# A change to a kernel

A Trainium2 kernel in raw Bass. Each change is traced through the code before it is run; then its result is given, and at the end why.

## The inputs

The reference program's inputs, by name, type and shape:

~~~text
x: float32 [64, 128, 256]
ctx_1024: float32 [64, 128, 256]
mask_BxSxS2_ff1: float32 [64, 128, 128]
g_xattn: float32 [1]
g_ffn: float32 [1]
L0_xattn_Wq: float32 [256, 256]
L0_xattn_bq: float32 [256]
L0_xattn_Wk: float32 [256, 256]
L0_xattn_bk: float32 [256]
L0_xattn_Wv: float32 [256, 256]
L0_xattn_bv: float32 [256]
L0_xattn_Wo: float32 [256, 256]
L0_xattn_bo: float32 [256]
L0_ffn_gate_w: float32 [8, 256]
L0_ffn_w_gate: float32 [8, 1024, 256]
L0_ffn_w_up: float32 [8, 1024, 256]
L0_ffn_w_down: float32 [8, 256, 1024]
~~~

## The kernel

This version passes the check below. Parts that the changes do not touch are left out, as marked.

~~~python
from contextlib import ExitStack
import concourse.bass as bass
from concourse import mybir
F32 = mybir.dt.float32
F32R = mybir.dt.float32r
F16 = mybir.dt.float16
BF16 = mybir.dt.bfloat16
ALU = mybir.AluOpType
ACT = mybir.ActivationFunctionType
AXX = mybir.AxisListType.X
B, S, D = 64, 128, 256
H, DH = 16, 16
E, FF, K = 8, 1024, 32
P = 128
DC = D // P
FC = FF // P
GB = 4
G = B // GB
T = GB * S
HU = 4
UB = H // HU
U = GB * UB
HC = P // DH
VP = 3 * DH
# ... lines 25 to 30 left out
class Chain:
    def __init__(self, eng, sem, base=0):
        self.eng, self.sem, self.base, self.n = eng, sem, base, 0
    def mark(self, ins):
        self.n += 1
        ins.then_inc(self.sem, 1)
    def settle(self):
        self.eng.wait_ge(self.sem, self.base + self.n)
    def link(self, ins):
        self.mark(ins)
        self.settle()
class Room:
    def __init__(self, nc, ctx, tag):
        self.nc, self.ctx, self.tag = nc, ctx, tag
    def sb(self, name, shape, dt):
        return self.ctx.enter_context(self.nc.sbuf_tensor(f"{self.tag}_{name}", shape, dt))
    def ps(self, name, shape, dt):
        return self.ctx.enter_context(self.nc.psum_tensor(f"{self.tag}_{name}", shape, dt))
    def sem(self, name):
        return self.ctx.enter_context(self.nc.semaphore(f"{self.tag}_{name}"))
def raw(ap):
    return ap.bitcast(F32)
def constants(nc, keep, a):
    c = {
        "id32": keep.sb("id32", [P, P], F32),
        "id16": keep.sb("id16", [P, P], F16),
# ... lines 57 to 63 left out
    with ExitStack() as ctx:
# ... lines 65 to 69 left out
        def _(sp):
# ... lines 71 to 73 left out
        def _(act):
# ... lines 75 to 77 left out
        def _(pool):
            chain = Chain(pool, pool_link)
# ... lines 80 to 85 left out
            for name in ("id32", "id16", "idb"):
                chain.mark(nc.gpsimd.affine_select(out=c[name][:], in_=c[name][:], compare_op=ALU.not_equal, fill=1.0,
                                                   base=0, pattern=[[-1, P]], channel_multiplier=1))
            for half in range(DC):
                v = c["own"][:, half, :, :]
                for sign, base in ((1, K * EC * half), (-1, K - 1 - K * EC * half)):
                    chain.link(nc.gpsimd.affine_select(out=v, in_=v, compare_op=ALU.is_ge, fill=0.0, base=base,
# ... lines 93 to 99 stand in the diff
        WN = ("q", "k", "v", "o")
        wraw = r.sb("wraw", [P, DC, D], F32)
        whi = {n: r.sb(f"w{n}hi", [P, DC, D], F32R) for n in WN}
        wlo = {n: r.sb(f"w{n}lo", [P, DC, D], F32R) for n in WN}
        gateT = r.sb("gateT", [P, DC, E], F32)
        bqk = r.sb("bqk", [P, 2, DC], F32)
        bvo = r.sb("bvo", [P, 2, D], F32)
        minus_half = r.sb("minus_half", [P, GB], F32)
        after = r.sb("after", [P, 4], F32)
        eps = r.sb("eps", [P, GB], F32)
        x_in = r.sb("x_in", [P, GB, D], F32)
        x_res = r.sb("x_res", [P, GB, D], F32)
# ... lines 112 to 118 stand in the diff
        rstd = r.sb("rstd", [P, 2, GB], F32)
        xn = r.sb("xn", [P, GB, D], F32)
        xnhi = r.sb("xnhi", [P, DC, T], F32R)
        xnlo = r.sb("xnlo", [P, DC, T], F32R)
        qhi = r.sb("qhi", [P, 2, DC, T], F32R)
        qlo = r.sb("qlo", [P, 2, DC, T], F32R)
        kk = r.sb("kk", [P, 2, DC, T], F32R)
        kb = [r.sb(f"kb{i}", [P, 2, DC, HC, 2 * S], F32R) for i in range(2)]
        v32 = r.sb("v32", [P, 2, D], F32)
        vr = r.sb("vr", [P, 2, D], F32)
# ... lines 129 to 137 stand in the diff
        on = r.sb("on", [P, 2, GB, D], F32)
# ... lines 139 to 145 stand in the diff
        lsum = r.sb("lsum", [P, GB], F32)
        score_ps = [r.ps(f"score{i}", [P, HU, S], F32) for i in range(2)]
        pT_ps = [r.ps(f"pT_ps{i}", [P, 2, HU, S], F16) for i in range(2)]
        o_ps = [r.ps(f"o_ps{i}", [P, 512], F32) for i in range(2)]
        m_ps = [r.ps(f"m_ps{i}", [P, 512], F32) for i in range(2)]
        w_loaded, w_split, w_link = r.sem("w_loaded"), r.sem("w_split"), r.sem("w_link")
        w_hi = r.sem("w_hi")
        const_loaded, bias_ready = r.sem("const_loaded"), r.sem("bias_ready")
# ... lines 154 to 166 stand in the diff
        pT_out = [r.sem("pT_out_even"), r.sem("pT_out_odd")]
        o_read, on_ready = r.sem("o_read"), r.sem("on_ready")
        oT_full, ohi_ready, o_split = r.sem("oT_full"), r.sem("ohi_ready"), r.sem("o_split")
        wo_full, x2_ready, stats2_ready, rstd2_ready, xln_ready = (
            r.sem(n) for n in ("wo_full", "x2_ready", "stats2_ready", "rstd2_ready", "xln_ready"))
        xres_biased = r.sem("xres_biased")
        xlnT_full, xlnT_out, lg_full, lg_out, lgx_ready, aff_ready = (
            r.sem(n) for n in ("xlnT_full", "xlnT_out", "lg_full", "lg_out", "lgx_ready", "aff_ready"))
        x2_stored, xln_stored = r.sem("x2_stored"), r.sem("xln_stored")
        x_v = a["x"].rearrange("(g b) p d -> g p b d", b=GB)
        y_v = a["ctxT"].rearrange("(c p) (g t) -> g p c t", p=P, t=T)
        mask_v = a["mask"].rearrange("(g b) q k -> g q b k", b=GB)
# ... lines 179 to 195 stand in the diff
            for n, name in enumerate(WN):
                if n:
                    sp.wait_ge(w_split, n)
                sp.dma_start(wraw[:], a[f"w{name}T"].rearrange("(c p) n -> p c n", p=P)).then_inc(w_loaded, 16)
            sp.dma_start(gateT[:], a["gateT"].rearrange("(c p) n -> p c n", p=P)).then_inc(const_loaded, 16)
            with nc.allow_non_contiguous_dma(reason="bias columns, once"):
                sp.dma_start(bqk[:, 0, :], a["bq"].rearrange("(c p) -> p c", p=P)).then_inc(const_loaded, 16)
# ... lines 203 to 235 stand in the diff
            sp.wait_ge(xln_stored, 16 * G)
        @block.gpsimd
        def _(pool):
# ... lines 239 to 242 left out
            pool.wait_ge(rstd_link, 1)
            pool.wait_ge(bias_ready, 1)
            def rsqrt(n, ready, done, base):
# ... lines 246 to 273 stand in the diff
            pe.wait_ge(w_split, 4)
            pe.wait_ge(const_loaded, 80)
            def three(out, whi_, wlo_, xhi_, xlo_, first, last):
# ... lines 277 to 285 stand in the diff
                    pair, t = b // 2, slice((b % 2) * S, (b % 2 + 1) * S)
                    u = (g - 1) * U + s
                    if s == 0:
                        pe.wait_ge(q_split, g * 2)
                    if s % (U // 2) == 0:
                        pe.wait_ge(k_spread[pair], g * 16 * 2 * HC)
                    if not isinstance(g, int) or g > 1 or s >= 2:
                        pe.wait_ge(negs_ready, u - 1)
                    q1 = qhi[:, old, ch, b * S:(b + 1) * S]
                    q2 = qlo[:, old, ch, b * S:(b + 1) * S]
# ... lines 296 to 339 stand in the diff
                                                           on[:, par, b, ch * P:(ch + 1) * P], c["id32"][:])
                            last.then_inc(oT_full, 1)
                    if has_c and C_WO <= s < C_WO + GB:
                        b = s - C_WO
                        if b == 0:
                            pe.wait_ge(o_split, (g - 1) * 2)
                        t = slice(b * S, (b + 1) * S)
# ... lines 347 to 349 left out
                        if b % 2:
                            last.then_inc(wo_full, 1)
                    if has_c and s == C_LNT:
                        pe.wait_ge(xln_ready, g - 1)
# ... lines 354 to 358 left out
                    if has_c and s == C_LG:
                        pe.wait_ge(xlnT_out, (g - 1) * 2)
                        for b in range(GB):
                            for ch in range(DC):
                                last = nc.tensor.matmul(m_ps[0][:, b * E:(b + 1) * E], xlnT[:, ch, b * S:(b + 1) * S],
                                                        gateT[:, ch, :], start=(ch == 0), stop=(ch == DC - 1))
# ... lines 365 to 375 stand in the diff
                                                           xn[:, b, ch * P:(ch + 1) * P], c["id32"][:])
                            last.then_inc(xnT_full, 1)
                    if has_a and s in (A_Q, A_K):
                        name, hi, lo, full = ("q", xnhi, xnlo, q_full) if s == A_Q else ("k", yhi, ylo, k_full)
                        if s == A_Q:
                            pe.wait_ge(xn_split, (g + 1) * 2)
                        else:
                            pe.wait_ge(y_split, (g + 1) * 2)
                            pe.wait_ge(yhi_ready, g + 1)
# ... lines 385 to 391 left out
                    if has_a and A_V <= s < A_V + GB:
                        b = s - A_V
                        if b == 0:
                            pe.wait_ge(k_split, (g + 1) * 2)
# ... lines 396 to 399 left out
                        if b % 2:
                            last.then_inc(v_full, 1)
            steps(pe, step)
        @block.scalar
        def _(act):
            for n, name in enumerate(WN):
# ... lines 406 to 444 stand in the diff
                        nc.scalar.activation(lgx[:], lg[:], ACT.Exp).then_inc(lg_out, 1)
# ... lines 446 to 459 stand in the diff
                        for ch in range(DC):
                            act.wait_ge(k_full, g * 2 + ch + 1)
                            if not isinstance(g, int) or g > 0:
                                for pair in range(2):
# ... lines 464 to 469 stand in the diff
            for n, name in enumerate(WN):
                dve.wait_ge(w_hi, n + 1)
                nc.vector.scalar_tensor_tensor(out=wlo[name][:], in0=wraw[:], scalar=-0.25 if name == "q" else 1.0,
                                               in1=whi[name][:], op0=ALU.mult, op1=ALU.subtract).then_inc(w_split, 1)
            dve.wait_ge(const_loaded, 80)
            nc.vector.tensor_scalar(bvo[:, 1, :], bvo[:, 1, :], c["tg"][:, 0:1], None, ALU.mult).then_inc(w_link, 1)
            nc.vector.tensor_scalar(bqk[:, 0, :], bqk[:, 0, :], -0.25, None, ALU.mult).then_inc(w_link, 1)
            dve.wait_ge(w_link, 2)
            nc.vector.tensor_copy(after[:, 0:2], bqk[:, 0, :]).then_inc(bias_ready, 1)
            def norm(x_tile, out, n, chain, ready, rstd_done, count, done):
                for b in range(GB):
                    chain.mark(nc.vector.bn_stats(stats[:, n, b, :], x_tile[:, b, :]))
                chain.settle()
                nc.vector.tensor_copy(after[:, 2 + n:3 + n], stats[:, n, 0, 0:1])
                for b in range(GB):
                    last = nc.vector.bn_aggr(mv[:, n, b, :], stats[:, n, b, :])
                last.then_inc(ready, 1)
            def normalise(x_tile, out, n, rstd_done, count, done):
                dve.wait_ge(rstd_done, count)
                for b in range(GB):
# ... lines 490 to 517 stand in the diff
                            last = nc.vector.tensor_tensor_reduce(
# ... lines 519 to 552 stand in the diff
                            nc.vector.tensor_tensor(olo[:, ch, :], m_ps[ch][:], ohi[:, ch, :], ALU.subtract).then_inc(o_split, 1)
                    if has_c and s in (C_WO + 1, C_WO + 3):
                        n = (s - C_WO) // 2
# ... lines 556 to 562 stand in the diff
                            in1=x_res[:, 2 * n:2 * n + 2, :], op0=ALU.mult, op1=ALU.add).then_inc(x2_ready, 1)
                    if has_c and s == C_WO + 3:
                        dve.wait_ge(x2_ready, (g - 1) * 2)
                        norm(x2, xln, 1, Chain(dve, ln2_link, (g - 2) * GB), stats2_ready, None, None, None)
                    if has_c and s == C_WO + 4:
                        if not isinstance(g, int) or g > 2:
                            dve.wait_ge(xln_stored, (g - 2) * 16)
                            dve.wait_ge(xlnT_full, (g - 2) * 2)
                        normalise(x2, xln, 1, rstd2_ready, g - 1, xln_ready)
                    if has_c and s == C_LG:
                        chain = Chain(dve, soft_link, (g - 2) * 5)
                        dve.wait_ge(lg_full, g - 1)
                        l3 = m_ps[0][:, 0:GB * E].rearrange("p (b e) -> p b e", e=E)
                        chain.link(nc.vector.tensor_reduce(lmax[:], l3, AXX, ALU.max))
                        nc.vector.tensor_tensor(lg[:], l3, lmax[:].unsqueeze(2).to_broadcast([P, GB, E]),
                                                ALU.subtract).then_inc(lgx_ready, 1)
                        dve.wait_ge(lg_out, g - 1)
# ... lines 580 to 584 left out
                    if has_a and s == A_XT:
                        for ch in range(DC):
                            dve.wait_ge(xnhi_ready, g * 2 + ch + 1)
                            nc.vector.tensor_tensor(xnlo[:, ch, :], m_ps[ch][:], xnhi[:, ch, :], ALU.subtract).then_inc(xn_split, 1)
                    if has_a and s == A_Q:
                        for ch in range(DC):
                            dve.wait_ge(qhi_ready, g * 2 + ch + 1)
                            nc.vector.scalar_tensor_tensor(out=qlo[:, par, ch, :], in0=m_ps[ch][:], scalar=bqk[:, 0, ch:ch + 1],
                                                           in1=qhi[:, par, ch, :], op0=ALU.add, op1=ALU.subtract).then_inc(q_split, 1)
                    if has_a and s == A_K:
                        for ch in range(DC):
                            dve.wait_ge(khi_ready, g * 2 + ch + 1)
                            nc.vector.scalar_tensor_tensor(out=kk[:, 1, ch, :], in0=m_ps[ch][:], scalar=bqk[:, 1, ch:ch + 1],
# ... lines 598 to 613 stand in the diff
        r = Room(nc, ctx, "g")
        work = r.sb("work", [P, RT, S], F32)
        top = r.sb("top", [P, RT, 8], F32)
        sel = r.sb("sel", [P, RT, S], F32)
        ones = r.sb("ones", [P, S], F32)
        rank = r.sb("rank", [P, RT, S], F32)
# ... lines 620 to 635 left out
        link, tr_full, pos_full, pos_out, aff_split = (r.sem(n) for n in ("link", "tr_full", "pos_full", "pos_out", "aff_split"))
        rank_ready = r.sem("rank_ready")
        x_loaded = [r.sem("x_loaded0"), r.sem("x_loaded1")]
# ... lines 639 to 642 left out
        xln_v = xln_dram.rearrange("(g b) p d -> g p b d", b=GB)
# ... lines 644 to 653 left out
        def _(sp):
            def load(g, par):
                sp.dma_start(xg[:, par], xln_v[g]).then_inc(x_loaded[par], 16)
            load(0, 0)
            load(1, 1)
            def step(g, par):
                sp.wait_ge(ghi_ready, (g + 1) * 4)
                sp.wait_ge(glo_ready, (g + 1) * 4)
                for x, t in ((0, ghi), (1, glo)):
                    for ch in range(DC):
                        dst = rows_dram[x, ch, g].rearrange("e p n -> p e n")
                        sp.dma_start(dst, raw(t[:, par, ch]).rearrange("p e b k -> p e (b k)")).then_inc(stored[par], 16)
# ... lines 666 to 678 left out
        def _(pe):
# ... lines 680 to 686 left out
            def step(g, par):
                pe.wait_ge(hot_ready, g + 1)
                pe.wait_ge(xlo_ready, g + 1)
                for ch in range(DC):
                    for n in range(2):
                        bank = x_ps[ch * 2 + n]
# ... lines 693 to 718 left out
        def _(act):
            def step(g, par):
                act.wait_ge(x_loaded[par], (g - par) * 8 + 16)
                if not isinstance(g, int) or g > 0:
                    act.wait_ge(x_full, g * 4)
                nc.scalar.activation(xhi[:], xg[:, par], ACT.Copy).then_inc(xhi_ready, 1)
                act.wait_ge(hot_ready, g + 1)
                if not isinstance(g, int) or g > 0:
                    act.wait_ge(g_full, g)
                nc.scalar.activation(hotb[:], hot[:, par].bitcast(F32), ACT.Copy).then_inc(hotb_ready, 1)
                for ch in range(DC):
                    for n in range(2):
                        act.wait_ge(x_full, g * 4 + ch * 2 + n + 1)
                        if later(g) and ch == 0 and n == 0:
                            act.wait_ge(stored[par], (g - par) * 32)
                        nc.scalar.activation(ghi[:, par, ch, :, 2 * n:2 * n + 2, :].rearrange("p e b k -> p b e k"),
                                             x_ps[ch * 2 + n][:], ACT.Copy).then_inc(ghi_ready, 1)
                act.wait_ge(hT_full, g + 1)
                nc.scalar.activation(c["onehotT"][:, bass.ds(g * GB, GB)], hT_ps[:], ACT.Copy).then_inc(hT_out, 1)
            pairs(act, step)
        @block.gpsimd
        def _(pool):
            def step(g, par):
                pool.wait_ge(xhi_ready, g + 1)
                nc.gpsimd.tensor_tensor(xlo[:], xg[:, par], xhi[:], ALU.subtract).then_inc(xlo_ready, 1)
            pairs(pool, step)
        @block.vector
        def _(dve):
            chain = Chain(dve, link)
# ... lines 748 to 795 left out
def experts(nc, c, a, rows_dram, out_dram):
    with ExitStack() as ctx:
# ... lines 798 to 808 left out
        yT = r.sb("yT", [P, DC, 512], F32)
# ... lines 810 to 814 left out
        w_loaded, w_hi, w_split = r.sem("w_loaded"), r.sem("w_hi"), r.sem("w_split")
        x_loaded = [r.sem("x_loaded0"), r.sem("x_loaded1")]
# ... lines 817 to 835 left out
        def _(sp):
# ... lines 837 to 877 left out
        def _(pe):
# ... lines 879 to 925 left out
        def _(act):
# ... lines 927 to 957 left out
        def _(dve):
# ... lines 959 to 997 left out
def combine(nc, c, a, x2_dram, rows_out_dram, y_dram):
    CB = 2
    with ExitStack() as ctx:
# ... lines 1001 to 1015 left out
        x2_v = x2_dram.rearrange("(n b) p d -> n p b d", b=CB)
        y_v = y_dram.rearrange("(n b) p d -> n p b d", b=CB)
# ... lines 1018 to 1029 left out
            def step(n, par):
                if later(n, 1):
                    sp.wait_ge(lo_ready, n - 1)
                    sp.wait_ge(y_ready, n - 1)
                sp.dma_start(rows[:, par], rows_v[n]).then_inc(loaded[par], 16)
                sp.dma_start(xres[:, par], x2_v[n]).then_inc(res_loaded[par], 16)
# ... lines 1036 to 1038 left out
            def step(n, par):
                if later(n, 1):
                    pool.wait_ge(full, n - 1)
                nc.gpsimd.tensor_copy(hot[:, par], c["onehotT"][:, bass.ds(n * CB, CB)]).then_inc(hot_ready, 1)
# ... lines 1043 to 1045 left out
            def step(n, par):
                act.wait_ge(gate_ready, n + 1)
                act.wait_ge(loaded[par], (n - par) * 8 + 16)
                if later(n, 1):
                    act.wait_ge(full, n - 1)
                for b in range(CB):
                    for h in range(DC):
                        last = nc.scalar.activation(rhi[:, par, b, h, :], rows[:, par, b, h, :], ACT.Copy,
                                                    scale=gate[:, par, b, h:h + 1])
                last.then_inc(hi_ready, 1)
                act.wait_ge(y_ready, n + 1)
                act.dma_start(y_v[n], y[:, par]).then_inc(stored[par], 16)
# ... lines 1058 to 1062 left out
            def step(n, par):
                pe.wait_ge(hot_ready, n + 1)
                pe.wait_ge(lo_ready, n + 1)
                if later(n, 1):
                    pe.wait_ge(y_ready, n - 1)
                for b in range(CB):
                    for h in range(DC):
                        for part, x in enumerate((rhi, rlo)):
                            last = nc.tensor.matmul(ps[par][:, b, :], hot[:, par, b, h, :], x[:, par, b, h, :],
                                                    start=(h == 0 and part == 0), stop=(h == DC - 1 and part == 1))
                last.then_inc(full, 1)
# ... lines 1074 to 1095 left out
def program(nc, a, y_dram):
    x2_dram = nc.dram_tensor("x2_scratch", [B, S, D], F32, kind="Internal").ap()
    xln_dram = nc.dram_tensor("xln_scratch", [B, S, D], F32, kind="Internal").ap()
# ... lines 1099 to 1128 left out
~~~

## The check

Each version is built for the chip and then run in the instruction-level simulator with its race detector on. The run must end, and the outputs must be finite and agree with the reference within bounds. A version can fail by a data race, a semaphore race, a deadlock, NaN or inf, wrong values, a read of memory that it has not written, or a refusal by the build. The simulator fills memory that was never written with NaN and refuses most reads of bytes that still belong to an earlier tile.

## Change 1, to the kernel above

~~~diff
--- before.py
+++ after.py
@@ -93,7 +93,7 @@
                                                        pattern=[[0, 3], [-sign * K, E]], channel_multiplier=sign))
             chain.settle()
     return c
-LT, LP = 3, 4
+LE, LH, LO, LT, LP, LD = 0, 2, 2, 4, 5, 6
 def attention(nc, c, a, x2_dram, xln_dram):
     with ExitStack() as ctx:
         r = Room(nc, ctx, "a")
@@ -112,7 +112,7 @@
         yT = r.sb("yT", [P, DC, T], F32)
         yhi = r.sb("yhi", [P, DC, T], F32R)
         ylo = r.sb("ylo", [P, DC, T], F32R)
-        mask = r.sb("mask", [P, GB, S], F32)
+        mask = wraw[:].rearrange("p c n -> p (c n)").rearrange("p (b q) -> p b q", b=GB)
         far = r.sb("far", [P, 2, GB, S], F32)
         stats = r.sb("stats", [P, 2, GB, 6], F32)
         mv = r.sb("mv", [P, 2, GB, 2], F32)
@@ -129,9 +129,9 @@
         v3 = r.sb("v3", [P, 2, GB, H, 3, DH], BF16)
         negs = r.sb("negs", [P, 2, HU, S], F32)
         negmax = r.sb("negmax", [P, 2, HU], F32)
-        prob = r.sb("prob", [P, 2, HU, S], F32)
+        prob = r.sb("prob", [P, 4, HU, S], F32)
         sums = r.sb("sums", [P, 2, H], F32)
-        rinv = r.sb("rinv", [P, H], F32)
+        rinv = r.sb("rinv", [P, 2, H], F32)
         phl = r.sb("phl", [P, 4, 2, HU, S], F16)
         pT = r.sb("pT", [P, 2, 2, HU, S], F16)
         osum = r.sb("osum", [P, 2, H // 2, DH], F32)
@@ -139,7 +139,7 @@
         ohi, olo = xnhi, xnlo
         x2 = r.sb("x2", [P, GB, D], F32)
         xln = r.sb("xln", [P, GB, D], F32)
-        xlnT = r.sb("xlnT", [P, DC, T], F32)
+        xlnT = x_in[:].rearrange("p b d -> p (b d)").rearrange("p (c t) -> p c t", c=DC)
         lg = r.sb("lg", [P, GB, E], F32)
         lgx = r.sb("lgx", [P, GB, E], F32)
         lmax = r.sb("lmax", [P, GB], F32)
@@ -154,13 +154,14 @@
         kb_zero = r.sem("kb_zero")
         x_loaded, y_loaded, mask_loaded, xres_loaded = (r.sem(n) for n in ("x_loaded", "y_loaded", "mask_loaded", "xres_loaded"))
         y_split, yhi_ready = r.sem("y_split"), r.sem("yhi_ready")
-        ln_link, ln2_link, v_link, soft_link, on_link = (r.sem(n) for n in ("ln_link", "ln2_link", "v_link", "soft_link", "on_link"))
+        ln_link, ln2_link, soft_link, on_link = (r.sem(n) for n in ("ln_link", "ln2_link", "soft_link", "on_link"))
         stats_ready, rstd_ready, xn_ready, rstd_link = (r.sem(n) for n in ("stats_ready", "rstd_ready", "xn_ready", "rstd_link"))
         xnT_full, xnhi_ready, xn_split = r.sem("xnT_full"), r.sem("xnhi_ready"), r.sem("xn_split")
         q_full, qhi_ready, q_split = r.sem("q_full"), r.sem("qhi_ready"), r.sem("q_split")
         k_full, khi_ready, k_split = r.sem("k_full"), r.sem("khi_ready"), r.sem("k_split")
         k_spread = [r.sem("k_spread0"), r.sem("k_spread1")]
         v_full, v_ready, far_ready = r.sem("v_full"), r.sem("v_ready"), r.sem("far_ready")
+        v32_ready, v1_ready, vr_ready, v2_ready = (r.sem(n) for n in ("v32_ready", "v1_ready", "vr_ready", "v2_ready"))
         score_full, negs_ready, prob_ready = r.sem("score_full"), r.sem("negs_ready"), r.sem("prob_ready")
         phi_ready, plo_ready = r.sem("phi_ready"), r.sem("plo_ready")
         pT_full, pv_done = r.sem("pT_full"), r.sem("pv_done")
@@ -179,17 +180,32 @@
         x2_v = x2_dram.rearrange("(g b) p d -> g p b d", b=GB)
         xln_v = xln_dram.rearrange("(g b) p d -> g p b d", b=GB)
         def steps(eng, step):
-            step(0, 0, True, False, False)
-            step(1, 1, True, True, False)
-            with eng.Fori(1, G // 2) as i:
-                step(i * 2, 0, True, True, True)
-                step(i * 2 + 1, 1, True, True, True)
-            step(G, 0, False, True, True)
-            step(G + 1, 1, False, False, True)
-        C_OT, C_WO, C_LNT, C_LG = 0, 2, 7, 9
-        C_RSTD = 5
-        A_XT, A_Q, A_K, A_V = 10, 12, 13, 14
-        SLOT = U + LP
+            step(-1, 1, False, False, False, True)
+            step(0, 0, True, False, False, True)
+            step(1, 1, True, True, False, True)
+            step(2, 0, True, True, True, True)
+            step(3, 1, True, True, True, True)
+            with eng.Fori(2, G // 2 - 1) as i:
+                step(i * 2, 0, True, True, True, True)
+                step(i * 2 + 1, 1, True, True, True, True)
+            step(G - 2, 0, True, True, True, True)
+            step(G - 1, 1, True, True, True, False)
+            step(G, 0, False, True, True, False)
+            step(G + 1, 1, False, False, True, False)
+        def by_head(t):
+            return t[:].rearrange("p b (h d) -> p (b h) d", d=DH)
+        def v_parts(par, n):
+            return [v3[:, par, 2 * n:2 * n + 2, :, i, :].rearrange("p b h d -> p (b h) d") for i in range(3)]
+        def lagging(g, s, lag, has_b, has_c):
+            if s >= lag:
+                return (s - lag, 1, (g - 1) * U + s - lag) if has_b else None
+            return (s - lag + U, 2, (g - 2) * U + s - lag + U) if has_c else None
+        def early(n, first):
+            return isinstance(n, int) and n < first
+        A_XT, A_Q, A_K, A_V = 0, 1, 3, 4
+        C_OT, C_WO, C_LNT, C_LG = 8, 9, 14, 15
+        C_RSTD = 13
+        L_STATS, L_Y, L_XN, A_FAR = 7, 8, 10, 3
         block = ctx.enter_context(nc.Block())
         @block.sync
         def _(sp):
@@ -203,33 +219,41 @@
                 sp.dma_start(bqk[:, 1, :], a["bk"].rearrange("(c p) -> p c", p=P)).then_inc(const_loaded, 16)
             sp.dma_start(bvo[:, 0, :], a["bv"].partition_broadcast(P)).then_inc(const_loaded, 16)
             sp.dma_start(bvo[:, 1, :], a["bo"].partition_broadcast(P)).then_inc(const_loaded, 16)
-            def step(g, par, has_a, has_b, has_c):
+            def step(g, par, has_a, has_b, has_c, has_l):
+                if has_l:
+                    if not early(g, 0):
+                        sp.wait_ge(y_split, (g + 1) * 2)
+                        sp.wait_ge(xn_ready, g + 1)
+                        if not early(g, 3):
+                            sp.wait_ge(lg_full, g - 2)
+                    sp.dma_start(x_in[:], x_v[g + 1]).then_inc(x_loaded, 16)
+                    sp.dma_start(yT[:], y_v[g + 1]).then_inc(y_loaded, 16)
                 if has_a:
-                    if not isinstance(g, int) or g > 0:
-                        sp.wait_ge(y_split, g * 2)
-                        sp.wait_ge(xn_ready, g)
+                    if not early(g, 1):
                         sp.wait_ge(far_ready, g)
-                    sp.dma_start(x_in[:], x_v[g]).then_inc(x_loaded, 16)
-                    sp.dma_start(yT[:], y_v[g]).then_inc(y_loaded, 16)
-                    sp.dma_start(mask[:], mask_v[g]).then_inc(mask_loaded, 16)
+                    else:
+                        sp.wait_ge(w_split, 4)
+                    sp.dma_start(mask, mask_v[g]).then_inc(mask_loaded, 16)
                 if has_c:
-                    if not isinstance(g, int) or g > 2:
+                    if not early(g, 3):
                         sp.wait_ge(x2_ready, (g - 2) * 2)
                     sp.dma_start(x_res[:], x_v[g - 2]).then_inc(xres_loaded, 16)
-                    sp.wait_ge(x2_ready, (g - 1) * 2)
-                    sp.dma_start(x2_v[g - 2], x2[:]).then_inc(x2_stored, 16)
-                    sp.wait_ge(xln_ready, g - 1)
-                    sp.dma_start(xln_v[g - 2], xln[:]).then_inc(xln_stored, 16)
-                if has_a:
-                    sp.wait_ge(k_split, (g + 1) * 2)
-                    for pair in range(2):
-                        if not isinstance(g, int) or g > 0:
+                for pair in range(2):
+                    if has_a:
+                        sp.wait_ge(k_split, (g + 1) * 2)
+                        if not early(g, 1):
                             sp.wait_ge(score_full, g * U - U // 2 + pair * U // 2)
                         for h in range(HC):
                             for x in range(2):
                                 sp.dma_start(raw(kb[pair][h * DH:(h + 1) * DH, x, :, h, :]),
                                              raw(kk[h * DH:(h + 1) * DH, x, :, pair * 2 * S:(pair + 1) * 2 * S])
                                              ).then_inc(k_spread[pair], 16)
+                    if has_c and pair == 0:
+                        sp.wait_ge(x2_ready, (g - 1) * 2)
+                        sp.dma_start(x2_v[g - 2], x2[:]).then_inc(x2_stored, 16)
+                if has_c:
+                    sp.wait_ge(xln_ready, g - 1)
+                    sp.dma_start(xln_v[g - 2], xln[:]).then_inc(xln_stored, 16)
             sp.wait_ge(kb_zero, 2)
             steps(sp, step)
             sp.wait_ge(x2_stored, 16 * G)
@@ -246,28 +270,35 @@
                 nc.gpsimd.tensor_tensor(rstd[:, n, :], mv[:, n, :, 1], eps[:], ALU.add).then_inc(rstd_link, 1)
                 pool.wait_ge(rstd_link, base)
                 nc.gpsimd.tensor_tensor(rstd[:, n, :], rstd[:, n, :], minus_half[:], ALU.pow).then_inc(done, 1)
-            def step(g, par, has_a, has_b, has_c):
-                if has_a:
-                    pool.wait_ge(stats_ready, g + 1)
-                    first = g if isinstance(g, int) and g < 2 else g + (g - 2)
-                    rsqrt(0, stats_ready, rstd_ready, first + 2)
-                    for h in range(DC):
-                        pool.wait_ge(yhi_ready, g + 1)
-                        nc.gpsimd.tensor_tensor(ylo[:, h, :], yT[:, h, :], yhi[:, h, :], ALU.subtract).then_inc(y_split, 1)
-                for s in range(U + 1):
-                    if has_b and s < U:
-                        u = (g - 1) * U + s
+            def step(g, par, has_a, has_b, has_c, has_l):
+                for s in range(U):
+                    if at := lagging(g, s, LO, has_b, has_c):
+                        v, back, u = at
                         pool.wait_ge(phi_ready, u + 1)
-                        nc.gpsimd.tensor_tensor(phl[:, s % 4, 1], prob[:, s % 2], phl[:, s % 4, 0],
+                        nc.gpsimd.tensor_tensor(phl[:, v % 4, 1], prob[:, v % 4], phl[:, v % 4, 0],
                                                 ALU.subtract).then_inc(plo_ready, 1)
+                    if has_l and s == L_STATS:
+                        pool.wait_ge(stats_ready, g + 2)
+                        rsqrt(0, stats_ready, rstd_ready, 1 + (g + 2) + (0 if early(g, 2) else g - 2))
+                    if has_l and s == L_Y:
+                        for h in range(DC):
+                            pool.wait_ge(yhi_ready, g + 2)
+                            nc.gpsimd.tensor_tensor(ylo[:, h, :], yT[:, h, :], yhi[:, h, :], ALU.subtract).then_inc(y_split, 1)
                     if has_c and s == 2:
                         pool.wait_ge(xres_loaded, (g - 1) * 16)
                         nc.gpsimd.tensor_tensor(x_res[:], x_res[:], bvo[:, 1:2, :].to_broadcast([P, GB, D]),
                                                 ALU.add).then_inc(xres_biased, 1)
                     if has_c and s == C_RSTD:
                         pool.wait_ge(stats2_ready, g - 1)
-                        before = G if isinstance(g, int) and g >= G else g + 1
-                        rsqrt(1, stats2_ready, rstd2_ready, 1 + before + (g - 1))
+                        norms = G if isinstance(g, int) and g >= G - 1 else g + 2
+                        rsqrt(1, stats2_ready, rstd2_ready, 1 + norms + (g - 1))
+                    if has_a and s in (A_V + 2, A_V + 4):
+                        n = (s - A_V) // 2 - 1
+                        v1, v2, v3_ = v_parts(par, n)
+                        pool.wait_ge(v1_ready, g * 2 + n + 1)
+                        nc.gpsimd.tensor_tensor(by_head(vr), by_head(v32), v1, ALU.subtract).then_inc(vr_ready, 1)
+                        pool.wait_ge(v2_ready, g * 2 + n + 1)
+                        nc.gpsimd.tensor_tensor(v3_, by_head(vr), v2, ALU.subtract).then_inc(v_ready, 1)
             steps(pool, step)
         @block.tensor
         def _(pe):
@@ -277,9 +308,8 @@
                 nc.tensor.matmul(out, whi_, xhi_, start=first, stop=False)
                 nc.tensor.matmul(out, whi_, xlo_, start=False, stop=False)
                 return nc.tensor.matmul(out, wlo_, xhi_, start=False, stop=last)
-            def step(g, par, has_a, has_b, has_c):
+            def step(g, par, has_a, has_b, has_c, has_l):
                 old = 1 - par
-                c_ = g - 2
                 def scores(s):
                     b, m = s // UB, s % UB
                     ch, h0 = m // 2, (m % 2) * HU
@@ -296,44 +326,42 @@
                     k1 = kb[pair][:, 0, ch, h0:h0 + HU, t]
                     k2 = kb[pair][:, 1, ch, h0:h0 + HU, t]
                     three(score_ps[s % 2][:], q1, q2, k1, k2, True, True).then_inc(score_full, 1)
-                def transposes(s):
-                    u = (g - 1) * U + s
+                def transposes(v, back, u):
                     pe.wait_ge(plo_ready, u + 1)
-                    if not isinstance(g, int) or g > 1 or s >= 2:
-                        pe.wait_ge(pT_out[s % 2], (g - 1) * (U // 2) + s // 2)
+                    if not early(u, 2):
+                        pe.wait_ge(pT_out[v % 2], (g - back) * (U // 2) + v // 2)
                     for part in range(2):
                         for h in range(HU):
-                            last = nc.tensor.transpose(pT_ps[s % 2][:, part, h, :], phl[:, s % 4, part, h, :], c["id16"][:])
+                            last = nc.tensor.transpose(pT_ps[v % 2][:, part, h, :], phl[:, v % 4, part, h, :], c["id16"][:])
                     last.then_inc(pT_full, 1)
-                def values(s):
-                    b, m = s // UB, s % UB
-                    u = (g - 1) * U + s
-                    if s == 0:
-                        pe.wait_ge(v_ready, g * 2)
-                    pe.wait_ge(pT_out[s % 2], (g - 1) * (U // 2) + s // 2 + 1)
-                    if m % 2 == 0 and (not isinstance(g, int) or g > 1 or s >= UB):
-                        pe.wait_ge(o_read, (g - 1) * GB * 2 + b * 2 + m // 2 - 1)
+                def values(v, back, u):
+                    b, m = v // UB, v % UB
+                    pe.wait_ge(v_ready, (g - back + 1) * 2)
+                    pe.wait_ge(pT_out[v % 2], (g - back) * (U // 2) + v // 2 + 1)
+                    if m % 2 == 0 and not early(u, UB):
+                        pe.wait_ge(o_read, (g - back) * GB * 2 + b * 2 + m // 2 - 1)
                     bank = o_ps[m // 2]
                     for h in range(HU):
                         at = ((m % 2) * HU + h) * VP
                         for part in range(2):
-                            last = nc.tensor.matmul(bank[:, at:at + VP], pT[:, s % 2, part, h, :],
-                                                    v3[:, old, b, m * HU + h, :, :].rearrange("p n d -> p (n d)"),
+                            last = nc.tensor.matmul(bank[:, at:at + VP], pT[:, v % 2, part, h, :],
+                                                    v3[:, old if back == 1 else par, b, m * HU + h, :, :].rearrange("p n d -> p (n d)"),
                                                     start=(part == 0), stop=(part == 1))
                     last.then_inc(pv_done, 1)
-                for s in range(SLOT):
-                    if has_b and s < U:
+                for s in range(U):
+                    if has_b:
                         scores(s)
-                    if has_b and 0 <= s - LT < U:
-                        transposes(s - LT)
-                    if has_b and 0 <= s - LP < U:
-                        values(s - LP)
+                    if at := lagging(g, s, LT, has_b, has_c):
+                        transposes(*at)
+                    if at := lagging(g, s, LP, has_b, has_c):
+                        values(*at)
                     if has_c and s == C_OT:
                         pe.wait_ge(on_ready, (g - 1) * GB * 2)
-                        if isinstance(g, int) and g > G:
-                            pe.wait_ge(lg_out, g - 2)
+                        if has_a:
+                            pe.wait_ge(v32_ready, (g + 1) * 2)
                         else:
-                            pe.wait_ge(v_ready, g * 2)
+                            pe.wait_ge(v32_ready, G * 2)
+                            pe.wait_ge(lgx_ready, g - 2)
                         for ch in range(DC):
                             for b in range(GB):
                                 last = nc.tensor.transpose(m_ps[ch][:, b * S:(b + 1) * S],
@@ -365,11 +393,11 @@
                         last.then_inc(lg_full, 1)
                     if has_a and s == A_XT:
                         pe.wait_ge(xn_ready, g + 1)
-                        if has_c:
-                            pe.wait_ge(lg_out, g - 1)
-                            pe.wait_ge(xlnT_out, (g - 1) * 2)
-                        elif g > 0:
-                            pe.wait_ge(v_ready, g * 2)
+                        if not early(g, 3):
+                            pe.wait_ge(lgx_ready, g - 2)
+                            pe.wait_ge(xlnT_out, (g - 2) * 2)
+                        elif not early(g, 1):
+                            pe.wait_ge(v32_ready, g * 2)
                         for ch in range(DC):
                             for b in range(GB):
                                 last = nc.tensor.transpose(m_ps[ch][:, b * S:(b + 1) * S],
@@ -406,39 +434,36 @@
                 act.wait_ge(w_loaded, 16 * (n + 1))
                 nc.scalar.activation(whi[name][:], wraw[:], ACT.Copy, scale=-0.25 if name == "q" else 1.0).then_inc(w_hi, 1)
             act.wait_ge(bias_ready, 1)
-            def step(g, par, has_a, has_b, has_c):
-                old = 1 - par
-                for s in range(SLOT):
-                    if has_b and s < U:
-                        u = (g - 1) * U + s
+            def step(g, par, has_a, has_b, has_c, has_l):
+                for s in range(U):
+                    if at := lagging(g, s, LE, has_b, has_c):
+                        v, back, u = at
+                        b, m = v // UB, v % UB
                         act.wait_ge(negs_ready, u + 1)
-                        if not isinstance(g, int) or g > 1 or s >= 2:
-                            act.wait_ge(plo_ready, u - 1)
-                        b, m = s // UB, s % UB
-                        if s % UB == 0 and (not isinstance(g, int) or g > 1 or b >= 2):
-                            act.wait_ge(on_ready, ((g - 1) * GB + b - 1) * 2)
+                        if not early(u, 4):
+                            act.wait_ge(plo_ready, u - 3)
+                        if m == 0 and not early(u, 2 * UB):
+                            act.wait_ge(on_ready, (g - back) * GB * 2 + (b - 1) * 2)
                         for h in range(HU):
-                            last = nc.scalar.activation(prob[:, s % 2, h, :], negs[:, s % 2, h, :], ACT.Exp, scale=-1.0,
-                                                        bias=negmax[:, s % 2, h:h + 1],
+                            last = nc.scalar.activation(prob[:, v % 4, h, :], negs[:, v % 2, h, :], ACT.Exp, scale=-1.0,
+                                                        bias=negmax[:, v % 2, h:h + 1],
                                                         accum_out=sums[:, b % 2, m * HU + h:m * HU + h + 1])
                         last.then_inc(prob_ready, 1)
-                    if has_b and 0 <= s - LT < U and (s - LT) % 2 == 0:
-                        v = s - LT
-                        u = (g - 1) * U + v
+                    if (at := lagging(g, s, LT, has_b, has_c)) and at[0] % 2 == 0:
+                        v, back, u = at
                         act.wait_ge(pT_full, u + 1)
-                        if not isinstance(g, int) or g > 1 or v >= 2:
+                        if not early(u, 2):
                             act.wait_ge(pv_done, u - 1)
                         nc.scalar.activation(pT[:, 0], pT_ps[0][:], ACT.Copy).then_inc(pT_out[0], 1)
                     if has_c and s == C_OT:
                         for ch in range(DC):
                             act.wait_ge(oT_full, (g - 2) * 2 + ch + 1)
-                            act.wait_ge(q_full, (g if not isinstance(g, int) or g < G else G) * 2)
+                            act.wait_ge(q_full, (g + 1 if has_a else G) * 2)
                             nc.scalar.activation(ohi[:, ch, :], m_ps[ch][:], ACT.Copy).then_inc(ohi_ready, 1)
                     if has_c and s == C_LNT:
                         for ch in range(DC):
                             act.wait_ge(xlnT_full, (g - 2) * 2 + ch + 1)
-                            if not isinstance(g, int) or g > 2:
-                                act.wait_ge(lg_full, g - 2)
+                            act.wait_ge(xn_ready, g + 2 if has_l else G)
                             nc.scalar.activation(xlnT[:, ch, :], m_ps[ch][:], ACT.Copy).then_inc(xlnT_out, 1)
                     if has_c and s == C_LG:
                         act.wait_ge(lgx_ready, g - 1)
@@ -446,14 +471,16 @@
                     if has_a and s == A_XT:
                         for ch in range(DC):
                             act.wait_ge(xnT_full, g * 2 + ch + 1)
-                            if has_c:
-                                act.wait_ge(wo_full, (g - 1) * 2)
-                            elif g > 0:
+                            if not early(g, 3):
+                                act.wait_ge(wo_full, (g - 2) * 2)
+                            elif not early(g, 1):
                                 act.wait_ge(q_full, g * 2)
                             nc.scalar.activation(xnhi[:, ch, :], m_ps[ch][:], ACT.Copy).then_inc(xnhi_ready, 1)
                     if has_a and s == A_Q:
                         for ch in range(DC):
                             act.wait_ge(q_full, g * 2 + ch + 1)
+                            if not early(g, 2):
+                                act.wait_ge(score_full, (g - 1) * U)
                             nc.scalar.activation(qhi[:, par, ch, :], m_ps[ch][:], ACT.Identity,
                                                  bias=bqk[:, 0, ch:ch + 1]).then_inc(qhi_ready, 1)
                     if has_a and s == A_K:
@@ -464,6 +491,15 @@
                                     act.wait_ge(k_spread[pair], g * 16 * 2 * HC)
                             nc.scalar.activation(kk[:, 0, ch, :], m_ps[ch][:], ACT.Identity,
                                                  bias=bqk[:, 1, ch:ch + 1]).then_inc(khi_ready, 1)
+                    if has_a and s in (A_V + 2, A_V + 4):
+                        n = (s - A_V) // 2 - 1
+                        v1, v2, _ = v_parts(par, n)
+                        act.wait_ge(v32_ready, g * 2 + n + 1)
+                        if not early(g, 2):
+                            act.wait_ge(pv_done, (g - 1) * U)
+                        nc.scalar.activation(v1, by_head(v32), ACT.Copy).then_inc(v1_ready, 1)
+                        act.wait_ge(vr_ready, g * 2 + n + 1)
+                        nc.scalar.activation(v2, by_head(vr), ACT.Copy).then_inc(v2_ready, 1)
             steps(act, step)
         @block.vector
         def _(dve):
@@ -490,28 +526,16 @@
                     last = nc.vector.tensor_scalar(out[:, b, :], x_tile[:, b, :], mv[:, n, b, 0:1], rstd[:, n, b:b + 1],
                                                    ALU.subtract, ALU.mult)
                 last.then_inc(done, 1)
-            def step(g, par, has_a, has_b, has_c):
+            def step(g, par, has_a, has_b, has_c, has_l):
                 old = 1 - par
-                if has_a:
-                    dve.wait_ge(x_loaded, (g + 1) * 16)
-                    norm(x_in, xn, 0, Chain(dve, ln_link, g * GB), stats_ready, None, None, None)
-                    dve.wait_ge(y_loaded, (g + 1) * 16)
-                    if not isinstance(g, int) or g > 0:
-                        dve.wait_ge(v_full, g * 2)
-                    nc.vector.tensor_copy(yhi[:], yT[:]).then_inc(yhi_ready, 1)
-                    dve.wait_ge(mask_loaded, (g + 1) * 16)
-                    nc.vector.tensor_scalar(far[:, par], mask[:], -1.0, -1e9, ALU.add, ALU.mult).then_inc(far_ready, 1)
-                    if not isinstance(g, int) or g > 0:
-                        dve.wait_ge(xnT_full, g * 2)
-                    normalise(x_in, xn, 0, rstd_ready, g + 1, xn_ready)
-                for s in range(SLOT + 2):
-                    if has_b and s < U:
+                for s in range(U):
+                    if has_b:
                         u = (g - 1) * U + s
                         b = s // UB
                         dve.wait_ge(score_full, u + 1)
                         if s == 0:
                             dve.wait_ge(far_ready, g)
-                        if not isinstance(g, int) or g > 1 or s >= 2:
+                        if not early(u, 2):
                             dve.wait_ge(prob_ready, u - 1)
                         nc.vector.tensor_copy(after[:, s % 2:s % 2 + 1], score_ps[s % 2][:, 0, 0:1])
                         for h in range(HU):
@@ -519,34 +543,48 @@
                                 out=negs[:, s % 2, h, :], in0=score_ps[s % 2][:, h, :], in1=far[:, old, b, :], scale=1.0,
                                 scalar=3.0e38, op0=ALU.add, op1=ALU.min, accum_out=negmax[:, s % 2, h:h + 1])
                         last.then_inc(negs_ready, 1)
-                    if has_b and 0 <= s - 1 < U:
-                        v = s - 1
-                        u = (g - 1) * U + v
+                    if at := lagging(g, s, LH, has_b, has_c):
+                        v, back, u = at
                         dve.wait_ge(prob_ready, u + 1)
-                        if not isinstance(g, int) or g > 1 or v >= 4:
+                        if not early(u, 4):
                             dve.wait_ge(pT_full, u - 3)
-                        nc.vector.tensor_copy(phl[:, v % 4, 0], prob[:, v % 2]).then_inc(phi_ready, 1)
-                    if has_b and 0 <= s - LT < U and (s - LT) % 2:
-                        v = s - LT
-                        u = (g - 1) * U + v
+                        nc.vector.tensor_copy(phl[:, v % 4, 0], prob[:, v % 4]).then_inc(phi_ready, 1)
+                    if (at := lagging(g, s, LT, has_b, has_c)) and at[0] % 2:
+                        v, back, u = at
                         dve.wait_ge(pT_full, u + 1)
-                        if not isinstance(g, int) or g > 1 or v >= 2:
+                        if not early(u, 2):
                             dve.wait_ge(pv_done, u - 1)
                         nc.vector.tensor_copy(pT[:, 1], pT_ps[1][:]).then_inc(pT_out[1], 1)
-                    v = s - LP - 1
-                    if has_b and 0 <= v < U and v % 2:
-                        u = (g - 1) * U + v
+                    if (at := lagging(g, s, LD, has_b, has_c)) and at[0] % 2:
+                        v, back, u = at
                         b, half = v // UB, (v % UB) // 2
+                        n = (g - back) * (U // 2) + (v - 1) // 2
                         hs = slice(half * HC, (half + 1) * HC)
-                        chain = Chain(dve, on_link, (g - 1) * (U // 2) + (v - 1) // 2)
+                        chain = Chain(dve, on_link, n)
+                        chain.mark(nc.vector.reciprocal(rinv[:, b % 2, hs], sums[:, b % 2, hs]))
                         dve.wait_ge(pv_done, u + 1)
                         nc.vector.tensor_reduce(osum[:, half], o_ps[half][:, 0:HC * VP].rearrange("p (h n d) -> p h d n", n=3, d=DH),
                                                 AXX, ALU.add).then_inc(o_read, 1)
-                        chain.link(nc.vector.reciprocal(rinv[:, hs], sums[:, b % 2, hs]))
-                        dve.wait_ge(o_read, (g - 1) * GB * 2 + b * 2 + half + 1)
+                        chain.settle()
+                        dve.wait_ge(o_read, n + 1)
                         nc.vector.tensor_tensor(
-                            on[:, old, b, half * P:(half + 1) * P].rearrange("p (h d) -> p h d", d=DH), osum[:, half],
-                            rinv[:, hs].unsqueeze(2).to_broadcast([P, HC, DH]), ALU.mult).then_inc(on_ready, 1)
+                            on[:, old if back == 1 else par, b, half * P:(half + 1) * P].rearrange("p (h d) -> p h d", d=DH),
+                            osum[:, half], rinv[:, b % 2, hs].unsqueeze(2).to_broadcast([P, HC, DH]), ALU.mult).then_inc(on_ready, 1)
+                    if has_a and s == A_FAR:
+                        dve.wait_ge(mask_loaded, (g + 1) * 16)
+                        nc.vector.tensor_scalar(far[:, par], mask, -1.0, -1e9, ALU.add, ALU.mult).then_inc(far_ready, 1)
+                    if has_l and s == L_STATS:
+                        dve.wait_ge(x_loaded, (g + 2) * 16)
+                        norm(x_in, xn, 0, Chain(dve, ln_link, (g + 1) * GB), stats_ready, None, None, None)
+                    if has_l and s == L_Y:
+                        dve.wait_ge(y_loaded, (g + 2) * 16)
+                        if has_a:
+                            dve.wait_ge(v_full, (g + 1) * 2)
+                        nc.vector.tensor_copy(yhi[:], yT[:]).then_inc(yhi_ready, 1)
+                    if has_l and s == L_XN:
+                        if has_a:
+                            dve.wait_ge(xnT_full, (g + 1) * 2)
+                        normalise(x_in, xn, 0, rstd_ready, g + 2, xn_ready)
                     if has_c and s == C_OT:
                         for ch in range(DC):
                             dve.wait_ge(ohi_ready, (g - 2) * 2 + ch + 1)
@@ -556,7 +594,7 @@
                         dve.wait_ge(wo_full, (g - 2) * 2 + n + 1)
                         if n == 0:
                             dve.wait_ge(xres_biased, g - 1)
-                            if not isinstance(g, int) or g > 2:
+                            if not early(g, 3):
                                 dve.wait_ge(x2_stored, (g - 2) * 16)
                         nc.vector.scalar_tensor_tensor(
                             out=x2[:, 2 * n:2 * n + 2, :], in0=m_ps[n][:].rearrange("p (b d) -> p b d", b=2), scalar=c["tg"][:, 0:1],
@@ -598,16 +636,11 @@
                                                            in1=kk[:, 0, ch, :], op0=ALU.add, op1=ALU.subtract).then_inc(k_split, 1)
                     if has_a and s in (A_V + 1, A_V + 3):
                         n = (s - A_V) // 2
-                        chain = Chain(dve, v_link, (g * 2 + n) * 4)
                         dve.wait_ge(v_full, g * 2 + n + 1)
-                        part = [v3[:, par, 2 * n:2 * n + 2, :, i, :].rearrange("p b h d -> p (b h) d") for i in range(3)]
-                        flat = lambda t: t[:].rearrange("p b (h d) -> p (b h) d", d=DH)
-                        chain.link(nc.vector.tensor_tensor(v32[:], m_ps[n][:].rearrange("p (b d) -> p b d", b=2),
-                                                           bvo[:, 0:1, :].to_broadcast([P, 2, D]), ALU.add))
-                        chain.link(nc.vector.tensor_copy(part[0], flat(v32)))
-                        chain.link(nc.vector.tensor_tensor(flat(vr), flat(v32), part[0], ALU.subtract))
-                        chain.link(nc.vector.tensor_copy(part[1], flat(vr)))
-                        nc.vector.tensor_tensor(part[2], flat(vr), part[1], ALU.subtract).then_inc(v_ready, 1)
+                        if not early(g, 1) or n:
+                            dve.wait_ge(v_ready, g * 2 + n)
+                        nc.vector.tensor_tensor(v32[:], m_ps[n][:].rearrange("p (b d) -> p b d", b=2),
+                                                bvo[:, 0:1, :].to_broadcast([P, 2, D]), ALU.add).then_inc(v32_ready, 1)
             steps(dve, step)
 def gather(nc, c, a, xln_dram, rows_dram):
     with ExitStack() as ctx:
~~~

### Trace

1. The hunks in order.
 - Lags become LE=0, LH=LO=2, LT=4, LP=5, LD=6.
 - `mask` becomes a view of `wraw`, and `xlnT` a view of `x_in`.
 - `prob` has 4 slots and `rinv` 2.
 - `v_link` goes; `v32_ready, v1_ready, vr_ready, v2_ready` come.
 - `steps` starts at -1 with a flag `has_l`; slots are reordered (A_XT=0, A_Q=1, A_K=3, A_V=4, C_OT=8, C_WO=9, C_RSTD=13, C_LNT=14, C_LG=15, L_STATS=7, L_Y=8, L_XN=10, A_FAR=3). `lagging` and `early` are added.
 - SP loads x and y one group ahead and interleaves the kb spread with the stores.
 - Pool gets ylo, rsqrt and two v subtractions in the slot loop.
 - PE: transposes and values run over into the next step; m_ps waits change.
 - ACT: exp, pT copies, new waits, v1 and v2.
 - DVE: all lagged work, plus far, norm, yhi, normalise and a shorter V.

2. Sizes. `wraw` is DC*D = 512 fp32 per partition and `mask` was GB*S = 512. `x_in` is 4*256 = 1024, and `xlnT` was 2*512 = 1024. The views match. Space: `prob` adds 4096 bytes and `rinv` 64, while 2048 and 4096 go, so the total shrinks.

3. Is `wraw` free when mask 0 lands? SP does `sp.wait_ge(w_split, 4)`; DVE increments w_split after reading wraw and after `dve.wait_ge(w_hi, n + 1)`, so both readers are done. Later trips wait `far_ready, g`, which counts the far writes of groups 0..g-1. Closed.

4. `x_in` against `xlnT`. In step g, ACT writes xlnT at s=14 after `act.wait_ge(xn_ready, g + 2 if has_l else G)`, so normalise has read x_in. The next load, in step g+1, waits `lg_full, g - 2` with its own g: at step 3 that is 1, the LG of step 2. At step 15 no load follows, but ACT has already waited lgx_ready 13 in step 14, which follows lg_full. Ordered.

5. The rsqrt counts. rstd_link starts at 1. Step -1 waits for 1+1+0 = 2, step 0 for 3, step 1 for 4, step 2 for 5 and then 1+4+1 = 6 at C_RSTD, step 3 for 1+5+1 = 7. Step 15 waits for 1+16+14 = 31, after 16 first norms and 14 second ones. They agree.

6. The V chain. At n=0 DVE writes v32 at s=5; at s=6 ACT writes v1, Pool vr, ACT v2, and Pool the third part, then v_ready. DVE at s=7 waits `v_ready, g * 2 + n` = 2g+1 before rewriting v32, by which time both readers are done. v3[par] is rewritten after `pv_done, (g - 1) * U`, and the values of group g-2 end at s=4 (v=15 = s-5+16). Pool touches only SBUF here, as the Trainium skill's PSUM page demands. Sound.

7. pT and prob. ACT writes `prob[:, v % 4]` after plo_ready u-3, which covers unit u-4, the earlier tenant. `pT_out[v % 2]` counts (g-back)*8 + v//2, which matches one copy per parity. qhi[par] waits score_full (g-1)*16, all scores of the step before. These hold.

8. `sums`. ACT at m == 0 waits `act.wait_ge(on_ready, (g - back) * GB * 2 + (b - 1) * 2)`. LE=0 gives back=1. Who supplies that count, and in which slot? DVE's divide block runs for odd v = s-6, one increment of on_ready each. Block b-2 ends at v = 4b-5, which DVE meets at s = 4b+1, one slot after the exp at s = 4b that needs it. So ACT at slot 4b depends on DVE passing slot 4b. Does anything in DVE's slot 4b need ACT's later work in the same slot?

9. Step 1 (g=1): at s=0 and s=4, u is 0 and 4, so early(u, 8) skips the wait. At s=8, u=8 and the wait is 0+2 = 2, that is v=3 at DVE slot 9. DVE slot 8 holds negs(8), the phl copy of v=6 and L_Y (y_loaded, v_full); none needs ACT past its exp at s=8. Slot 9 needs prob_ready only up to unit 7, and pT_full for v=5, whose plo came at Pool s=7. It goes through. At s=12 the wait is 4, supplied by v=7 at DVE slot 13. Slot 12 is negs(12), needing prob_ready 11, and the phl copy of v=10, needing prob_ready 11, both satisfied. Step 1 ends.

10. Step 2 (g=2, all flags true), s=0: u=16, not early, b=0, m=0. The wait is 1*8 + (0-1)*2 = 6. DVE's increments by the end of step 1: at s=15, v=9, so v=1,3,5,7,9 give 5. In step 2, s=0, lagging gives v = 0-6+16 = 10, even, so none is added. The sixth comes from v=11 at s=1 of step 2.

11. DVE in step 2, s=0, ends with `if has_a and s == A_XT:` and `dve.wait_ge(xnhi_ready, g * 2 + ch + 1)` = 5. xnhi_ready has received 2 in step 0 and 2 in step 1, so 4. The fifth is ACT's `nc.scalar.activation(xnhi...)` under `if has_a and s == A_XT`, which stands after the exp block of the same slot. ACT is stopped at the exp's on_ready wait. Each engine's queue takes its waits in order, so neither can step over.

12. Can anything else raise either semaphore? on_ready is incremented only by DVE's multiply in the LD block, xnhi_ready only by that ACT copy. The cycle is ACT (on_ready 6) on DVE slot 1, and DVE slot 0 (xnhi_ready 5) on ACT slot 0. No schedule or timing breaks it. A similar cycle stands at s=8 with ohi_ready, where ACT waits for DVE slot 9 and DVE's C_OT waits for ACT's ohi.

13. Is anything met earlier? In steps -1 to 1: x_in and yT reloads wait y_split and xn_ready; yhi waits v_full; the m_ps reuse waits `v32_ready, g * 2` at step 1; kb waits score_full. No race is seen there. The omitted lines do not change the order of the ACT and DVE blocks, which is printed.

14. Weighing: the views, counts and v chain hold; the on_ready wait at ACT's slot 0 of step 2 is certain to block on every schedule. The forecast is that the run stops with ACT and DVE waiting on each other in step 2.

Verdict before the run: it deadlocks (chance of passing: 3 in 100).

### Result

The version deadlocked.

~~~text
DeadlockException: Deadlock detected!
simulate(): machine quiescent with 27 timeline(s) still parked — deadlock:
  core 0 I-1595: parked on SemWait { wait: SyncWait { sync_type: semaphore, id: 149, ant_name: Some("a_pT_out_even"), wait_mode: sem_ge_imm, wait_value: Some(7), wait_reg: None }, receive_overhead_ns: 12 }
  core 0 I-206: parked on SemWait { wait: SyncWait { sync_type: semaphore, id: 132, ant_name: Some("a_k_split"), wait_mode: sem_ge_imm, wait_value: Some(6), wait_reg: None }, receive_overhead_ns: 0 }
  core 0 I-5575: parked on SemWait { wait: SyncWait { sync_type: semaphore, id: 152, ant_name: Some("a_on_ready"), wait_mode: sem_ge_imm, wait_value: Some(6), wait_reg: None }, receive_overhead_ns: 8 }
  core 0 I-645: parked on SemWait { wait: SyncWait { sync_type: semaphore, id: 145, ant_name: Some("a_phi_ready"), wait_mode: sem_ge_imm, wait_value: Some(16), wait_reg: None }, receive_overhead_ns: 35 }
[cut]
~~~

## Trying a fix

Steps 10 and 11 found it: I-5575 parked on a_on_ready at 6 is ACT's slot-0 wait in step 2. Exps m=0 and m=1 overwrite only half 0 of `sums`, so count 5 suffices; half 1 needs its wait at m=2. Step 12's slot 8 gets the same cure.

~~~diff
--- before.py
+++ after.py
@@ -443,6 +443,6 @@
                         if not early(u, 4):
                             act.wait_ge(plo_ready, u - 3)
-                        if m == 0 and not early(u, 2 * UB):
-                            act.wait_ge(on_ready, (g - back) * GB * 2 + (b - 1) * 2)
+                        if m % 2 == 0 and not early(u, 2 * UB):
+                            act.wait_ge(on_ready, (g - back) * GB * 2 + (b - 2) * 2 + m // 2 + 1)
                         for h in range(HU):
                             last = nc.scalar.activation(prob[:, v % 4, h, :], negs[:, v % 2, h, :], ACT.Exp, scale=-1.0,
~~~

ACT at slot 4b now needs v = 4b-7, divided at DVE slot 4b-1; at slot 4b+2 it needs v = 4b-5, divided at slot 4b+1. Both suppliers stand in earlier slots, so slots 0 and 8 no longer close a cycle. Each half of `sums` still waits for its own reciprocal. The remaining risk is a fault in later steps that the stop hid; the printed counts for m_ps, x_in and the v chain recount correctly. Chance of passing: 88 in 100.

The patched version passed the check.

The run confirms the half-wise wait: the check ends with no deadlock or race reported. The patched version was not run on a chip. The patch cures the fault and gives up no part of the change. Its exps at m = 0 and m = 2 each wait for a divide only one slot back, and `on_ready` asks for the multiply, although the reciprocal alone, counted by `on_link`, frees `sums`. The printed lines show no other place to mend.

## Why change 1 failed

The rule comes from the code: each engine waits in its own program order, so a wait must not need an increment that its partner issues only after a wait for an instruction that stands behind the first wait.

Before the change, the block's last divide stood at DVE slot 4b (`v = s - LP - 1`), ahead of that slot's A and C work, and the loop `range(SLOT + 2)` drained every divide within its own step. LD = 6 moves that divide one slot later, and the loop `range(U)` with `lagging` lets it spill into the next step.

A chip would hang as well (not run): the Trainium skill's TensorE page calls ACT and DVE strict FIFO.

The trace in hindsight. The forecast was right, and by the real cause. Steps 10 and 11 decided it. The printed part of the message shows ACT's end of the cycle; DVE's end, its wait on xnhi_ready, follows from the code. The message places the stop in step 2, so the passages of steps 9 and 13 through steps -1 to 1 held as far as a deadlock goes. The further cycle in step 12, at s = 8 with ohi_ready, is real by the code, though the run stopped before it. In the patched version that wait becomes 8 + 0 + 1 = 9, met by v = 1 at DVE slot 7 of the same step. Step 13 rests in part on left-out lines. The pass of the patched version supports the views of `wraw` and `x_in`, which it keeps.

To carry over. When a lag in a software pipeline grows, recount each buffer-reuse wait that the lagged work supplies, in every slot and across the step's end where work spills over. Check that the increment it needs does not stand behind a wait for something that the blocked engine issues only after its own wait.
